# Reordering of the ScalarE and VectorE streams in a two-layer graph kernel: first Relu of a batch, magnitudes, operand splits and normalisation steps

A Trainium2 kernel in raw Bass, reviewed for correctness before it was run.

## The reference

~~~python
import numpy as np
import jax
import jax.numpy as jnp
def _softmax(x, axis=-1):
    return jax.nn.softmax(x, axis=axis)
def _gelu(x):
    return jax.nn.gelu(x, approximate=True)
def _silu(x):
    return jax.nn.silu(x)
def _sigmoid(x):
    return jax.nn.sigmoid(x)
def _layernorm(x, axis=-1, eps=1e-05):
    m = jnp.mean(x, axis=axis, keepdims=True)
    v = jnp.var(x, axis=axis, keepdims=True)
    return (x - m) / jnp.sqrt(v + eps)
def _scatter_add(tgt, idx, src, axis=0):
    return tgt.at[idx].add(src)
def _segment_sum(src, seg, n):
    return jax.ops.segment_sum(src, seg, n)
kernel_name = 'mk_adj_resnorm_d2_adj_r2_579776'
def setup_inputs(seed: int=0):
    np.random.seed(seed)
    _w = jnp.asarray
    def _rec_inputs():
        import jax
        import jax.numpy as jnp
        _gk = jax.random.key(seed)
        x = 7.22e-05 + 1 * jax.random.normal(jax.random.fold_in(_gk, 1), (8, 1024, 256), jnp.float32)
        _w = (1.0 + jnp.arange(1024, dtype=jnp.float32)) ** (-0.5)
        _w = _w / _w.mean()
        _pij = jnp.clip(0.0078125 * _w[:, None] * _w[None, :], 0.0, 1.0)
        _a = jax.random.uniform(jax.random.fold_in(_gk, 2), (8, 1024, 1024)) < _pij
        _a = jnp.logical_or(_a, jnp.swapaxes(_a, -1, -2))
        _a = jnp.logical_or(_a, jnp.eye(1024, dtype=bool))
        _af = _a.astype(jnp.float32)
        _af = _af * jax.random.uniform(jax.random.fold_in(_gk, 3), (8, 1024, 1024), jnp.float32, 0.05, 1)
        adj = _af
        return (x, adj)
    x, adj = _rec_inputs()
    def _L0_gnn_setup():
        import jax, jax.numpy as jnp
        import numpy as np
        key = jax.random.key(seed)
        k1, k2, k3 = jax.random.split(key, 3)
        B, N, F, D = (8, 1024, 256, 256)
        x = jax.random.normal(k1, (B, N, F), dtype=jnp.float32)
        a = jax.random.uniform(k2, (B, N, N), dtype=jnp.float32)
        kernel = jax.random.normal(k3, (F, D), dtype=jnp.float32) * (1.0 / np.sqrt(F))
        return {'x': x, 'a': a, 'kernel': kernel}
    _L0_gnn_all = _L0_gnn_setup()
    _L0_gnn_in = {k: v for k, v in _L0_gnn_all.items() if k in ('kernel',)}
    del _L0_gnn_all
    def _L1_gnn_setup():
        import jax, jax.numpy as jnp
        import numpy as np
        EPS = 1e-06
        key = jax.random.key(seed)
        k1, k2, k3 = jax.random.split(key, 3)
        B, N, F, O = (8, 2048, 256, 256)
        x = jax.random.normal(k1, (B, N, F), dtype=jnp.float32)
        adj = jax.random.uniform(k2, (B, N, N), dtype=jnp.float32)
        W = jax.random.normal(k3, (O, 2 * F), dtype=jnp.float32) * (1.0 / np.sqrt(2 * F))
        return {'x': x, 'adj': adj, 'W': W}
    _L1_gnn_all = _L1_gnn_setup()
    _L1_gnn_in = {k: v for k, v in _L1_gnn_all.items() if k in ('W',)}
    del _L1_gnn_all
    return {'x': x, 'adj': adj, 'L0_gnn_kernel': _L0_gnn_in['kernel'], 'L1_gnn_W': _L1_gnn_in['W']}
def reference(x, adj, L0_gnn_kernel, L1_gnn_W):
    import jax
    import jax.numpy as jnp
    def _L0_gnn_ref(x, a, kernel):
        import jax, jax.numpy as jnp
        import numpy as np
        t = jnp.einsum('bnm,bmf->bnf', a, x)
        out = jnp.einsum('bnf,fd->bnd', t, kernel)
        out = jax.nn.relu(out)
        mask = (jnp.sum((x != 0).astype(jnp.float32), axis=-1, keepdims=True) > 0).astype(jnp.float32)
        return out * mask
    def _L1_gnn_ref(x, adj, W):
        import jax, jax.numpy as jnp
        import numpy as np
        EPS = 1e-06
        deg = jnp.sum(adj, axis=-1, keepdims=True)
        agg = jnp.einsum('bij,bjf->bif', adj, x) / jnp.maximum(deg, EPS)
        cat = jnp.concatenate([x, agg], axis=2)
        out = jnp.einsum('bnf,of->bno', cat, W)
        return jax.nn.relu(out)
    x = _layernorm(x + _L0_gnn_ref(x, adj, L0_gnn_kernel), axis=-1)
    x = _layernorm(x + _L1_gnn_ref(x, adj, L1_gnn_W), axis=-1)
    return x
_drawn_inputs = setup_inputs
def setup_inputs(seed=0):
    import zlib
    import numpy as np
    out = dict(_drawn_inputs(seed))
    spreads = {}
    factors = {}
    for name, (base, spread) in spreads.items():
        noise = np.random.default_rng([zlib.crc32(name.encode()), seed]).standard_normal(out[name].shape)
        drawn = base * np.exp(spread * noise) if base else spread * noise
        out[name] = jnp.asarray(drawn.astype(out[name].dtype))
    for name, factor in factors.items():
        out[name] = (out[name] * factor).astype(out[name].dtype)
    return out
~~~

## The kernel before

This version passed the check below.

~~~python
import concourse.bass as bass
from concourse import mybir
from contextlib import ExitStack
P = 128
def graph_layers(nc: bass.Bass, adjt: bass.AP, x: bass.AP, xt: bass.AP, k0: bass.AP, w1: bass.AP, out: bass.AP):
    fp32, fp16, bf16, u32 = mybir.dt.float32, mybir.dt.float16, mybir.dt.bfloat16, mybir.dt.uint32
    ALU = mybir.AluOpType
    ACT = mybir.ActivationFunctionType
    AX = mybir.AxisListType
    B, T = adjt.shape[0], adjt.shape[1]
    F = x.shape[3]
    FT = F // P
    N = T * P
    LN_EPS = 1e-5
    DEG_EPS = 1e-6
    TOP = 2.0 ** 14
    LEAST = 2.0 ** -59
    EXPONENT = 0x7F800000
    Y_DOWN = 2.0 ** -23
    X1_UP = 2.0 ** 11
    Z_DOWN = 2.0 ** -19
    HALF = T // 2
    AHEAD = 3
    ROWS = [(0,), (1, 2), (3, 4), (5, 6), (7,)] + [()] * 3
    MAGS = [(0, 1), (2,), (3,), (4,), (5,), (6,), (7,), ()]
    Y_AFTER = [(), (0,), (1,), (2,), (3,), (4, 5), (6, 7), ()]
    SPLITS = {1: 0, 3: 1, 5: 2}
    FIRST_SUMS = (0, 2, 3, 5)
    FIRST_MAXIMA = (1, 4, 6, 7)
    BEFORE = 4
    LATE = range(1, 4)
    ctx = ExitStack()
    with ctx:
        def sb(name, shape, dt=fp32):
            return ctx.enter_context(nc.sbuf_tensor(name, shape, dt))
        def ps(name, dt=fp32):
            return [ctx.enter_context(nc.psum_tensor(f"{name}{i}", [P, 512], dt)) for i in range(2)]
        def sem(name):
            return ctx.enter_context(nc.semaphore(name))
        adj_in = sb("adj_in", [P, T, T * P])
        adj_h, adj_l = sb("adj_h", [P, T, T * P], fp16), sb("adj_l", [P, T, T * P], fp16)
        x_in = sb("x_in", [P, T, F])
        xt_in = sb("xt_in", [P, FT, N])
        xt_h, xt_l = sb("xt_h", [P, FT, N], fp16), sb("xt_l", [P, FT, N], fp16)
        k_in, w_in = sb("k_in", [P, FT, F]), sb("w_in", [P, FT, 2 * F])
        k_h, k_l = sb("k_h", [P, FT, F], fp16), sb("k_l", [P, FT, F], fp16)
        w_h, w_l = sb("w_h", [P, FT, 2 * F], fp16), sb("w_l", [P, FT, 2 * F], fp16)
        ident = sb("ident", [P, P], fp16)
        y_h, y_l = sb("y_h", [P, T, F], fp16), sb("y_l", [P, T, F], fp16)
        z_h, z_l = sb("z_h", [P, T, F + 2], fp16), sb("z_l", [P, T, F], fp16)
        rel = sb("rel", [P, 2, F])
        pre0 = sb("pre0", [P, T, F])
        x1 = sb("x1", [P, T, F])
        x1_h, x1_l = sb("x1_h", [P, T, F], fp16), sb("x1_l", [P, T, F], fp16)
        x1t = sb("x1t", [P, 2, 2, FT, P], fp16)
        u = sb("u", [P, T, F])
        v = sb("v", [P, 2, F])
        pre1 = sb("pre1", [P, 2, F])
        res = sb("res", [P, T, F])
        stats = sb("stats", [P, 2, T, 6])
        moments = sb("moments", [P, 2, T, 2])
        std = sb("std", [P, 2, T])
        rstd = sb("rstd", [P, 2, T])
        eps0, eps1 = sb("eps0", [P, 1]), sb("eps1", [P, 1])
        root_first = sb("root_first", [P, 1])
        deg = sb("deg", [P, T])
        rdeg = sb("rdeg", [P, T])
        OF_X, OF_A, OF_W, OF_K = 0, 1, T + 1, T + 2
        mag, top, power, rec, scale, inv = (sb(n, [P, T + 3]) for n in ("mag", "top", "power", "rec", "scale", "inv"))
        def of(tile, first, count=1):
            return tile[:, first:first + count]
        x_s, k_s, w_s = of(scale, OF_X), of(scale, OF_K), of(scale, OF_W)
        deg_least = sb("deg_least", [P, T])
        abs_out = sb("abs_out", [P, 2, T * P], bf16)
        abs_quarter = sb("abs_quarter", [P, N // 2], bf16)
        abs_row = sb("abs_row", [P, 2, F], bf16)
        deg_q, deg_qe = sb("deg_q", [P, 1]), sb("deg_qe", [P, 1])
        row_mag, mask, unmask = sb("row_mag", [P, T]), sb("mask", [P, T]), sb("unmask", [P, T])
        xt_mag, xk_inv = sb("xt_mag", [P, 2 * FT]), sb("xk_inv", [P, 1])
        agg_inv = sb("agg_inv", [P, T])
        agg_ps, uz_ps, y_ps = ps("agg_ps"), ps("uz_ps"), ps("y_ps")
        def x_half(tile, half):
            return tile[:, :, half * N // 2:(half + 1) * N // 2]
        def is_first(b):
            return isinstance(b, int) and b == 0
        def y_banks(b):
            return y_ps + uz_ps
        tr_ps = [ctx.enter_context(nc.psum_tensor(f"tr_ps{i}", [P, 1024], fp16)) for i in range(2)]
        adj_loaded = [sem(f"adj_loaded{i}") for i in range(T)]
        x_loaded, xt_loaded, k_loaded, w_loaded = (sem(f"{n}_loaded") for n in ("x", "xt", "k", "w"))
        xt0_loaded = [sem(f"xt0_loaded{k}") for k in range(FT)]
        stored = [sem(f"stored{i}") for i in range(2)]
        ident_zero, consts = sem("ident_zero"), sem("consts")
        top_ready = sem("top_ready")
        stats_seen, mag_seen = sem("stats_seen"), sem("mag_seen")
        pre0_ready, x1l_ready = sem("pre0_ready"), sem("x1l_ready")
        y_done, agg0_done, agg1_done, tr_done, uz_done = (sem(f"{n}_done") for n in ("y", "agg0", "agg1", "tr", "uz"))
        adj_mag_ready, adjh_ready, xth_ready, kwh_ready = (sem(f"{n}_ready") for n in ("adj_mag", "adjh", "xth", "kwh"))
        yh_ready, zh_ready, u_ready, rel_ready = (sem(f"{n}_ready") for n in ("yh", "zh", "u", "rel"))
        xt_quarter_ready, row_mag_ready = sem("xt_quarter_ready"), sem("row_mag_ready")
        x1h_ready, x1t_ready = sem("x1h_ready"), sem("x1t_ready")
        std_ready = [sem(f"std{n}_ready") for n in range(2)]
        k_mag_ready, w_mag_ready, x_mag_ready = sem("k_mag_ready"), sem("w_mag_ready"), sem("x_mag_ready")
        xt_mag_ready, first_mag_ready = sem("xt_mag_ready"), sem("first_mag_ready")
        scale_step, scale_ready = sem("scale_step"), sem("scale_ready")
        mask_ready, agg_inv_ready, deg_least_ready = sem("mask_ready"), sem("agg_inv_ready"), sem("deg_least_ready")
        kwl_ready, xtl_ready, adjl_ready, yl_ready, zl_ready = (sem(f"{n}_ready") for n in ("kwl", "xtl", "adjl", "yl", "zl"))
        stats_ready = [sem(f"stats{n}_ready") for n in range(2)]
        moments_ready = [sem(f"moments{n}_ready") for n in range(2)]
        rstd_ready = [sem(f"rstd{n}_ready") for n in range(2)]
        x1_ready, deg_ready, rdeg_ready, agg1_free = sem("x1_ready"), sem("deg_ready"), sem("rdeg_ready"), sem("agg1_free")
        xk_inv_ready, unmask_ready, deg_q_ready = sem("xk_inv_ready"), sem("unmask_ready"), sem("deg_q_ready")
        pre1_ready, out_ready = sem("pre1_ready"), sem("out_ready")
        block = ctx.enter_context(nc.Block())
        @block.sync
        def _(sp):
            for h in range(2):
                sp.sem_inc(stored[h], 16)
            sp.dma_start(k_in[:], k0).then_inc(k_loaded, 16)
            for k in range(FT):
                sp.dma_start(xt_in[:, k], xt[0, :, k]).then_inc(xt0_loaded[k], 16)
            for i in range(T):
                sp.dma_start(adj_in[:, i], adjt[0, i]).then_inc(adj_loaded[i], 16)
            sp.dma_start(w_in[:], w1).then_inc(w_loaded, 16)
            sp.dma_start(x_in[:], x[0]).then_inc(x_loaded, 16)
            def load_adj(b, i):
                sp.wait_ge(adjl_ready, (b - 1) * T + i + 1)
                sp.dma_start(adj_in[:, i], adjt[b, i]).then_inc(adj_loaded[i], 16)
            def store_last(b):
                sp.wait_ge(out_ready, (b + 1) * T)
                sp.dma_start(out[b, :, HALF:T], res[:, HALF:T]).then_inc(stored[1], 16)
            def body(b, more):
                sp.wait_ge(xtl_ready, (b + 1) * 2)
                sp.dma_start(xt_in[:], xt[b + 1]).then_inc(xt_loaded, 16)
                for i in range(AHEAD, T):
                    load_adj(b + 1, i)
                sp.wait_ge(pre0_ready, (b + 1) * T)
                sp.dma_start(x_in[:], x[b + 1]).then_inc(x_loaded, 16)
                if more:
                    for i in range(AHEAD):
                        load_adj(b + 2, i)
                store_last(b)
            for i in range(AHEAD):
                load_adj(1, i)
            with sp.Fori(0, B - 2) as b:
                body(b, True)
            body(B - 2, False)
            store_last(B - 1)
            for h in range(2):
                sp.wait_ge(stored[h], 16 * (B + 1))
        @block.gpsimd
        def _(pool):
            nc.gpsimd.memset(ident[:], 0.0).then_inc(ident_zero, 1)
            nc.gpsimd.memset(z_h[:, :, F:F + 2], 1.0).then_inc(consts, 1)
            nc.gpsimd.memset(eps0[:], LN_EPS / X1_UP ** 2).then_inc(consts, 1)
            nc.gpsimd.memset(eps1[:], LN_EPS * X1_UP ** 2).then_inc(consts, 1)
            pool.wait_ge(ident_zero, 1)
            nc.gpsimd.affine_select(out=ident[:], in_=ident[:], compare_op=ALU.not_equal, fill=1.0, base=0,
                                    pattern=[[-1, P]], channel_multiplier=1).then_inc(consts, 1)
            def largest(first, count=1):
                pool.sem_inc(mag_seen, 1)
                nc.gpsimd.partition_all_reduce(of(top, first, count), of(mag, first, count), P,
                                               bass.bass_isa.ReduceOp.max).then_inc(top_ready, 1)
            def largest_data(b):
                pool.wait_ge(adj_mag_ready, (b - 1) * T + len(FIRST_SUMS) + T)
                pool.wait_ge(x_mag_ready, b + 1)
                largest(OF_X, 1 + T)
            def split_x1(b, i):
                pool.wait_ge(x1h_ready, b * T + i + 1)
                nc.gpsimd.tensor_tensor(x1_l[:, i], x1[:, i], x1_h[:, i], ALU.subtract).then_inc(x1l_ready, 1)
            def body(b, more):
                for i in range(T):
                    if more and i == T - 1:
                        largest_data(b + 1)
                    pool.wait_ge(rel_ready, b * T + i + 1)
                    nc.gpsimd.tensor_tensor(pre0[:, i], rel[:, i % 2], x_in[:, i], ALU.add).then_inc(pre0_ready, 1)
                    if i in LATE:
                        split_x1(b, i - 1)
                    if i + 1 not in LATE:
                        split_x1(b, i)
            pool.wait_ge(k_mag_ready, 1)
            largest(OF_K)
            pool.wait_ge(x_mag_ready, 1)
            largest(OF_X)
            pool.wait_ge(adj_mag_ready, sum(i < HALF for i in FIRST_SUMS))
            pool.wait_ge(first_mag_ready, sum(i < HALF for i in FIRST_MAXIMA))
            largest(OF_A, HALF)
            pool.wait_ge(adj_mag_ready, len(FIRST_SUMS))
            pool.wait_ge(first_mag_ready, len(FIRST_MAXIMA))
            pool.wait_ge(w_mag_ready, 1)
            largest(OF_A + HALF, HALF + 1)
            with pool.Fori(0, B - 1) as b:
                body(b, True)
            body(B - 1, False)
        @block.tensor
        def _(pe):
            def project_y(b, i):
                banks = y_banks(b)
                if not (is_first(b) and i < len(banks)):
                    pe.wait_ge(yl_ready, b * T + i + 1 - len(banks))
                if i % HALF == 0:
                    pe.wait_ge(xtl_ready, 2 * b + i // HALF + 1)
                passes = [(xt_h, k_h), (xt_h, k_l), (xt_l, k_h)]
                for k in range(FT):
                    for n, (a, r) in enumerate(passes):
                        last = nc.tensor.matmul(banks[i % len(banks)][:, 0:F], a[:, k, i * P:(i + 1) * P], r[:, k],
                                                start=(k == 0 and n == 0), stop=(k == FT - 1 and n == 2))
                last.then_inc(y_done, 1)
            def aggregate(i, high, low, wide, done, ks=range(T), parts_ready=None, count=0):
                for k in ks:
                    if parts_ready is not None:
                        pe.wait_ge(parts_ready, count + k + 1)
                    at = slice(k * P, (k + 1) * P)
                    nc.tensor.matmul(agg_ps[i % 2][:, 0:wide], adj_h[:, i, at], high[:, k, 0:wide],
                                     start=(k == 0), stop=False)
                    nc.tensor.matmul(agg_ps[i % 2][:, 0:F], adj_h[:, i, at], low[:, k, 0:F], start=False, stop=False)
                    last = nc.tensor.matmul(agg_ps[i % 2][:, 0:wide], adj_l[:, i, at], high[:, k, 0:wide],
                                            start=False, stop=(k == T - 1))
                if k == T - 1:
                    last.then_inc(done, 1)
            def transpose_x1(b, i):
                pe.wait_ge(x1l_ready, b * T + i + 1)
                for n, part in enumerate((x1_h, x1_l)):
                    for k in range(FT):
                        c = (n * FT + k) * P
                        last = nc.tensor.transpose(tr_ps[i % 2][:, c:c + P], part[:, i, k * P:(k + 1) * P], ident[:])
                last.then_inc(tr_done, 1)
            def project_uz(b, i):
                pe.wait_ge(x1t_ready, b * T + i + 1)
                if i == 0:
                    pe.wait_ge(kwl_ready, 2)
                if i >= 2:
                    pe.wait_ge(zl_ready, b * T + i - 1)
                passes = [(0, w_h), (0, w_l), (1, w_h)]
                for k in range(FT):
                    for n, (part, r) in enumerate(passes):
                        last = nc.tensor.matmul(uz_ps[i % 2][:], x1t[:, i % 2, part, k], r[:, k],
                                                start=(k == 0 and n == 0), stop=(k == FT - 1 and n == 2))
                last.then_inc(uz_done, 1)
            def layer0(b, i):
                pe.wait_ge(adjl_ready, b * T + i + 1)
                if i < 2:
                    pe.wait_ge(agg1_free, b * T + i + 1)
                else:
                    pe.wait_ge(rel_ready, b * T + i - 1)
                if i == 0:
                    aggregate(i, y_h, y_l, F, agg0_done, parts_ready=yl_ready, count=b * T)
                else:
                    aggregate(i, y_h, y_l, F, agg0_done)
            def part_of_layer1(b, i, first, end):
                aggregate(i, z_h, z_l, F + 1, agg1_done, range(first, end), parts_ready=zl_ready, count=b * T)
            def layer1(b, i):
                pe.wait_ge(agg1_free, b * T + i + 1)
                aggregate(i, z_h, z_l, F + 1, agg1_done)
            def body(b, more):
                for i in range(T):
                    layer0(b, i)
                    if i >= 2:
                        transpose_x1(b, i - 2)
                    if i >= 3:
                        project_uz(b, i - 3)
                transpose_x1(b, T - 2)
                pe.wait_ge(rel_ready, b * T + T - 1)
                part_of_layer1(b, 0, 0, 4)
                project_uz(b, T - 3)
                pe.wait_ge(rel_ready, b * T + T)
                part_of_layer1(b, 1, 0, 4)
                transpose_x1(b, T - 1)
                project_uz(b, T - 2)
                part_of_layer1(b, 0, 4, 5)
                part_of_layer1(b, 1, 4, 5)
                project_uz(b, T - 1)
                part_of_layer1(b, 0, 5, 7)
                part_of_layer1(b, 1, 5, 7)
                part_of_layer1(b, 0, 7, 8)
                part_of_layer1(b, 1, 7, 8)
                for i in range(1, T):
                    if i >= 2:
                        layer1(b, i)
                    if more:
                        for t in Y_AFTER[i]:
                            project_y(b + 1, t)
            pe.sem_inc(agg1_free, 2)
            pe.wait_ge(kwl_ready, 1)
            for i in range(T):
                project_y(0, i)
            pe.wait_ge(consts, 4)
            with pe.Fori(0, B - 1) as b:
                body(b, True)
            body(B - 1, False)
        @block.scalar
        def _(act):
            def magnitude(b, i, n, before):
                act.wait_ge(adj_loaded[i], 16 * (b + 1))
                if not (is_first(b) and n < 2):
                    act.wait_ge(adj_mag_ready, before + n - 1)
                nc.scalar.activation(abs_out[:, n % 2], adj_in[:, i], ACT.Abs, accum_out=of(mag, OF_A + i)).then_inc(adj_mag_ready, 1)
            def magnitude_first(i):
                magnitude(0, i, FIRST_SUMS.index(i), 0)
            def magnitude_next(b, i):
                magnitude(b, i, i, (b - 1) * T + len(FIRST_SUMS))
            def split_adj(b, i, first=False):
                if not first:
                    act.wait_ge(agg1_done, (b - 1) * T + i + 1)
                nc.scalar.activation(adj_h[:, i], adj_in[:, i], ACT.Copy, scale=of(scale, OF_A + i)).then_inc(adjh_ready, 1)
            def split_x(b, half):
                if half == 0 and not is_first(b):
                    act.wait_ge(scale_ready, BEFORE + b)
                    act.wait_ge(y_done, b * T)
                nc.scalar.activation(x_half(xt_h, half), x_half(xt_in, half), ACT.Copy, scale=x_s).then_inc(xth_ready, 1)
            def split_y(b, i):
                act.wait_ge(y_done, b * T + i + 1)
                nc.scalar.activation(y_h[:, i], y_banks(b)[i % len(y_banks(b))][:, 0:F], ACT.Copy, scale=Y_DOWN).then_inc(yh_ready, 1)
            def root(b, layer, i):
                act.wait_ge(moments_ready[layer], b * T + i + 1)
                nc.scalar.activation(std[:, layer, i:i + 1], moments[:, layer, i, 1:2], ACT.Sqrt,
                                     bias=(eps1 if layer else eps0)[:],
                                     scale=1.0 if layer else 1.0 / X1_UP ** 2).then_inc(std_ready[layer], 1)
            def split_x1(b, i):
                act.wait_ge(x1_ready, b * T + i + 1)
                nc.scalar.activation(x1_h[:, i], x1[:, i], ACT.Copy).then_inc(x1h_ready, 1)
            def row_sum(b, i):
                act.wait_ge(x_loaded, 16 * (b + 1))
                if not (is_first(b) and i < 2):
                    act.wait_ge(row_mag_ready, b * T + i - 1)
                nc.scalar.activation(abs_row[:, i % 2], x_in[:, i], ACT.Abs, accum_out=row_mag[:, i:i + 1]).then_inc(row_mag_ready, 1)
            def take_x1t(b, i):
                act.wait_ge(tr_done, b * T + i + 1)
                nc.scalar.activation(x1t[:, i % 2].rearrange("p a k m -> p (a k m)"), tr_ps[i % 2][:, 0:4 * P],
                                     ACT.Copy).then_inc(x1t_ready, 1)
            def take_uz(b, i):
                act.wait_ge(uz_done, b * T + i + 1)
                nc.scalar.activation(u[:, i], uz_ps[i % 2][:, 0:F], ACT.Copy, scale=of(inv, OF_W)).then_inc(u_ready, 1)
                nc.scalar.activation(z_h[:, i, 0:F], uz_ps[i % 2][:, F:2 * F], ACT.Copy, scale=Z_DOWN).then_inc(zh_ready, 1)
            def store_first(b):
                act.wait_ge(out_ready, b * T + HALF)
                act.dma_start(out[b, :, 0:HALF], res[:, 0:HALF]).then_inc(stored[0], 16)
            def body(b, more):
                for i in range(T):
                    act.wait_ge(agg0_done, b * T + i + 1)
                    if i == 0:
                        act.wait_ge(agg_inv_ready, b + 1)
                    nc.scalar.activation(rel[:, i % 2], agg_ps[i % 2][:, 0:F], ACT.Relu,
                                         scale=agg_inv[:, i:i + 1]).then_inc(rel_ready, 1)
                    if i in LATE:
                        split_x1(b, i - 1)
                    if i >= 2:
                        take_x1t(b, i - 2)
                    if i >= 3:
                        take_uz(b, i - 3)
                    if i:
                        root(b, 0, i)
                    if more:
                        for t in MAGS[i]:
                            magnitude_next(b + 1, t)
                    if i == 0:
                        root(b, 0, i)
                    if i == T - 1:
                        take_x1t(b, T - 2)
                    if i + 1 not in LATE:
                        split_x1(b, i)
                take_uz(b, T - 3)
                take_x1t(b, T - 1)
                if more:
                    split_x(b + 1, 0)
                take_uz(b, T - 2)
                if more:
                    split_x(b + 1, 1)
                take_uz(b, T - 1)
                for i in range(T):
                    if i >= 1:
                        root(b, 1, i - 1)
                    if more:
                        for t in Y_AFTER[i]:
                            split_y(b + 1, t)
                        split_adj(b + 1, i)
                        for t in ROWS[i]:
                            row_sum(b + 1, t)
                    if i == T - 2:
                        store_first(b)
                root(b, 1, T - 1)
            act.wait_ge(consts, 4)
            nc.scalar.activation(root_first[:], eps0[:], ACT.Sqrt)
            act.wait_ge(scale_ready, 1)
            nc.scalar.activation(k_h[:], k_in[:], ACT.Copy, scale=k_s).then_inc(kwh_ready, 1)
            act.wait_ge(xt0_loaded[FT - 1], 16)
            nc.scalar.activation(abs_quarter[:], xt_in[:, FT - 1, N // 2:N], ACT.Abs,
                                 accum_out=xt_mag[:, 2 * FT - 1:2 * FT]).then_inc(xt_quarter_ready, 1)
            magnitude_first(0)
            act.wait_ge(scale_ready, 2)
            split_x(0, 0)
            split_x(0, 1)
            magnitude_first(2)
            magnitude_first(3)
            split_y(0, 0)
            split_y(0, 1)
            act.wait_ge(scale_ready, 3)
            split_adj(0, 0, first=True)
            split_y(0, 2)
            split_y(0, 3)
            magnitude_first(5)
            split_y(0, 4)
            split_y(0, 5)
            split_adj(0, 1, first=True)
            split_y(0, 6)
            split_y(0, 7)
            split_adj(0, 2, first=True)
            split_adj(0, 3, first=True)
            for i in range(T):
                row_sum(0, i)
            act.wait_ge(scale_ready, BEFORE)
            nc.scalar.activation(w_h[:], w_in[:], ACT.Copy, scale=w_s).then_inc(kwh_ready, 1)
            for i in range(HALF, T):
                split_adj(0, i, first=True)
            with act.Fori(0, B - 1) as b:
                body(b, True)
            body(B - 1, False)
        @block.vector
        def _(dve):
            def link(ins, at):
                ins.then_inc(scale_step, 1)
                dve.wait_ge(scale_step, at)
            def scales(n, first, count=1):
                dve.wait_ge(top_ready, n + 1)
                t, p, r = (of(tile, first, count) for tile in (top, power, rec))
                at = n * STEPS
                link(nc.vector.tensor_scalar(r, t, LEAST, None, ALU.max), at + 1)
                link(nc.vector.tensor_scalar(p.bitcast(u32), r.bitcast(u32), EXPONENT, None, ALU.bitwise_and), at + 2)
                link(nc.vector.reciprocal(r, p), at + 3)
                link(nc.vector.tensor_scalar(of(inv, first, count), p, 1.0 / TOP, None, ALU.mult), at + 4)
                nc.vector.tensor_scalar(of(scale, first, count), r, TOP, None, ALU.mult).then_inc(scale_ready, 1)
            STEPS = 4
            def magnitude_first(i):
                dve.wait_ge(adj_loaded[i], 16)
                nc.vector.tensor_reduce(of(mag, OF_A + i), adj_in[:, i], AX.X, ALU.max,
                                        apply_absolute_value=True).then_inc(first_mag_ready, 1)
            def magnitude_x(b, q):
                if is_first(b):
                    dve.wait_ge(xt0_loaded[q // 2], 16)
                else:
                    dve.wait_ge(xt_loaded, 16 * b)
                nc.vector.tensor_reduce(xt_mag[:, q:q + 1], xt_in[:, q // 2, q % 2 * N // 2:(q % 2 + 1) * N // 2], AX.X, ALU.max,
                                        apply_absolute_value=True).then_inc(xt_mag_ready, 1)
            def join_magnitude_x(b):
                dve.wait_ge(xt_mag_ready, (b + 1) * 2 * FT - 1)
                nc.vector.tensor_reduce(of(mag, OF_X), xt_mag[:], AX.X, ALU.max).then_inc(x_mag_ready, 1)
            def split_x(b, half):
                dve.wait_ge(xth_ready, 2 * b + half + 1)
                nc.vector.scalar_tensor_tensor(x_half(xt_l, half), x_half(xt_in, half), x_s, x_half(xt_h, half),
                                               ALU.mult, ALU.subtract).then_inc(xtl_ready, 1)
            def split_adj(b, i):
                dve.wait_ge(adjh_ready, b * T + i + 1)
                nc.vector.scalar_tensor_tensor(adj_l[:, i], adj_in[:, i], of(scale, OF_A + i), adj_h[:, i],
                                               ALU.mult, ALU.subtract).then_inc(adjl_ready, 1)
            def split_y(b, i):
                dve.wait_ge(yh_ready, b * T + i + 1)
                nc.vector.scalar_tensor_tensor(y_l[:, i], y_banks(b)[i % len(y_banks(b))][:, 0:F], Y_DOWN, y_h[:, i],
                                               ALU.mult, ALU.subtract).then_inc(yl_ready, 1)
            def sums(b, layer, i):
                dve.wait_ge((pre0_ready, pre1_ready)[layer], b * T + i + 1)
                nc.vector.bn_stats(stats[:, layer, i], pre1[:, i % 2] if layer else pre0[:, i]).then_inc(stats_ready[layer], 1)
            def variance(b, layer, i):
                dve.wait_ge(stats_ready[layer], b * T + i + 1)
                dve.sem_inc(stats_seen, 1)
                nc.vector.bn_aggr(moments[:, layer, i], stats[:, layer, i]).then_inc(moments_ready[layer], 1)
            def inverse_root(b, layer, i):
                dve.wait_ge(std_ready[layer], b * T + i + 1)
                nc.vector.reciprocal(rstd[:, layer, i:i + 1], std[:, layer, i:i + 1]).then_inc(rstd_ready[layer], 1)
            def norm(b, layer, i):
                dve.wait_ge(rstd_ready[layer], b * T + i + 1)
                if layer and i % HALF == 0:
                    dve.wait_ge(stored[i // HALF], 16 * (b + 1))
                dst, pre, ready = (res[:, i], pre1[:, i % 2], out_ready) if layer else (x1[:, i], pre0[:, i], x1_ready)
                nc.vector.tensor_scalar(dst, pre, moments[:, layer, i, 0:1], rstd[:, layer, i:i + 1],
                                        ALU.subtract, ALU.mult).then_inc(ready, 1)
            def degree(b, i):
                dve.wait_ge(agg1_done, b * T + i + 1)
                nc.vector.tensor_scalar(deg[:, i:i + 1], agg_ps[i % 2][:, F:F + 1], deg_q[:], deg_least[:, i:i + 1],
                                        ALU.mult, ALU.max).then_inc(deg_ready, 1)
            def inverse_degree(b, i):
                dve.wait_ge(deg_ready, b * T + i + 1)
                nc.vector.reciprocal(rdeg[:, i:i + 1], deg[:, i:i + 1]).then_inc(rdeg_ready, 1)
            def divide(b, i):
                dve.wait_ge(rdeg_ready, b * T + i + 1)
                nc.vector.scalar_tensor_tensor(v[:, i % 2], agg_ps[i % 2][:, 0:F], rdeg[:, i:i + 1], u[:, i],
                                               ALU.mult, ALU.add).then_inc(agg1_free, 1)
            def residual(b, i):
                dve.wait_ge(agg1_free, 2 + b * T + i + 1)
                nc.vector.scalar_tensor_tensor(pre1[:, i % 2], v[:, i % 2], 0.0, x1[:, i],
                                               ALU.max, ALU.add).then_inc(pre1_ready, 1)
            def layer_scales(b):
                dve.wait_ge(row_mag_ready, (b + 1) * T)
                nc.vector.tensor_scalar(mask[:], row_mag[:], 0.0, None, ALU.is_gt).then_inc(mask_ready, 1)
                nc.vector.tensor_scalar(xk_inv[:], of(inv, OF_X), of(inv, OF_K), 1.0 / Y_DOWN, ALU.mult, ALU.mult).then_inc(xk_inv_ready, 1)
                dve.wait_ge(mask_ready, b + 1)
                nc.vector.tensor_tensor(unmask[:], of(inv, OF_A, T), mask[:], ALU.mult).then_inc(unmask_ready, 1)
                dve.wait_ge(xk_inv_ready, b + 1)
                dve.wait_ge(unmask_ready, b + 1)
                nc.vector.tensor_scalar(agg_inv[:], unmask[:], xk_inv[:], None, ALU.mult).then_inc(agg_inv_ready, 1)
            def split_z(b, i):
                dve.wait_ge(zh_ready, b * T + i + 1)
                nc.vector.scalar_tensor_tensor(z_l[:, i], uz_ps[i % 2][:, F:2 * F], Z_DOWN, z_h[:, i, 0:F],
                                               ALU.mult, ALU.subtract).then_inc(zl_ready, 1)
            def body(b, more):
                nc.vector.tensor_scalar(deg_least[:], of(scale, OF_A, T), deg_qe[:], None, ALU.mult).then_inc(deg_least_ready, 1)
                for i in range(T):
                    if i + AHEAD < T:
                        split_adj(b, i + AHEAD)
                    sums(b, 0, i)
                    variance(b, 0, i)
                    if i >= 3:
                        split_z(b, i - 3)
                    inverse_root(b, 0, i)
                    norm(b, 0, i)
                    if more and 3 <= i < 3 + 2 * FT:
                        magnitude_x(b + 1, i - 3)
                    if more and i == 2 + 2 * FT:
                        join_magnitude_x(b + 1)
                if more:
                    scales(BEFORE + b, OF_X, 1 + T)
                split_z(b, T - 3)
                split_z(b, T - 2)
                split_z(b, T - 1)
                if more:
                    split_x(b + 1, 0)
                    split_x(b + 1, 1)
                for i in range(T):
                    degree(b, i)
                    if i:
                        variance(b, 1, i - 1)
                    inverse_degree(b, i)
                    if more:
                        for t in Y_AFTER[i - 1] if i else ():
                            split_y(b + 1, t)
                    divide(b, i)
                    if i:
                        inverse_root(b, 1, i - 1)
                    residual(b, i)
                    if i:
                        norm(b, 1, i - 1)
                    sums(b, 1, i)
                    if more and i == T - 2:
                        layer_scales(b + 1)
                    if more and i in SPLITS:
                        split_adj(b + 1, SPLITS[i])
                variance(b, 1, T - 1)
                inverse_root(b, 1, T - 1)
                norm(b, 1, T - 1)
            dve.wait_ge(k_loaded, 16)
            nc.vector.tensor_reduce(of(mag, OF_K), k_in[:], AX.XY, ALU.max, apply_absolute_value=True).then_inc(k_mag_ready, 1)
            scales(0, OF_K)
            for q in range(2 * FT - 1):
                magnitude_x(0, q)
            dve.wait_ge(xt_quarter_ready, 1)
            join_magnitude_x(0)
            dve.wait_ge(kwh_ready, 1)
            nc.vector.scalar_tensor_tensor(k_l[:], k_in[:], k_s, k_h[:], ALU.mult, ALU.subtract).then_inc(kwl_ready, 1)
            scales(1, OF_X)
            magnitude_first(1)
            split_x(0, 0)
            split_x(0, 1)
            split_y(0, 0)
            scales(2, OF_A, HALF)
            split_y(0, 1)
            magnitude_first(4)
            split_y(0, 2)
            split_adj(0, 0)
            split_y(0, 3)
            magnitude_first(6)
            split_y(0, 4)
            split_y(0, 5)
            magnitude_first(7)
            split_y(0, 6)
            split_y(0, 7)
            split_adj(0, 1)
            split_adj(0, 2)
            dve.wait_ge(w_loaded, 16)
            nc.vector.tensor_reduce(of(mag, OF_W), w_in[:], AX.XY, ALU.max, apply_absolute_value=True).then_inc(w_mag_ready, 1)
            scales(3, OF_A + HALF, HALF + 1)
            layer_scales(0)
            dve.wait_ge(scale_ready, BEFORE)
            nc.vector.tensor_scalar(deg_q[:], w_s, Z_DOWN, None, ALU.mult).then_inc(deg_q_ready, 1)
            nc.vector.tensor_scalar(deg_qe[:], w_s, Z_DOWN * DEG_EPS, None, ALU.mult).then_inc(deg_q_ready, 1)
            dve.wait_ge(kwh_ready, 2)
            nc.vector.scalar_tensor_tensor(w_l[:], w_in[:], w_s, w_h[:], ALU.mult, ALU.subtract).then_inc(kwl_ready, 1)
            dve.wait_ge(deg_q_ready, 2)
            with dve.Fori(0, B - 1) as b:
                body(b, True)
            body(B - 1, False)
def kernel(x, adj, L0_gnn_kernel, L1_gnn_W):
    import numpy as np
    import concourse.bacc as bacc
    from concourse.bass_utils import run_bass_kernel_spmd
    x, adj, k0, w1 = (np.asarray(a) for a in (x, adj, L0_gnn_kernel, L1_gnn_W))
    B, N, F = x.shape
    T, FT = N // P, F // P
    arrays = {
        "adjt": adj.reshape(B, T, P, T, P).transpose(0, 1, 4, 3, 2).reshape(B, T, P, T * P),
        "x": x.reshape(B, T, P, F).transpose(0, 2, 1, 3),
        "xt": x.reshape(B, N, FT, P).transpose(0, 3, 2, 1),
        "k0": k0.reshape(FT, P, F).transpose(1, 0, 2),
        "w1": w1.reshape(F, 2, FT, P).transpose(3, 2, 1, 0).reshape(P, FT, 2 * F),
    }
    arrays = {n: np.ascontiguousarray(a) for n, a in arrays.items()}
    nc = bacc.Bacc("TRN2", target_bir_lowering=False, num_devices=1)
    aps = {n: nc.dram_tensor(n, a.shape, mybir.dt.from_np(a.dtype), kind="ExternalInput").ap() for n, a in arrays.items()}
    out = nc.dram_tensor("out", (B, P, T, F), mybir.dt.float32, kind="ExternalOutput").ap()
    graph_layers(nc, aps["adjt"], aps["x"], aps["xt"], aps["k0"], aps["w1"], out)
    result = run_bass_kernel_spmd(nc, [arrays], core_ids=[0]).results[0]["out"]
    return np.ascontiguousarray(result.transpose(0, 2, 1, 3)).reshape(B, N, F)
~~~

## The change

The change shortens the critical path between batches without altering any arithmetic. The first layer-0 Relu of the next batch is issued at the end of the current batch's ScalarE body, ahead of the last layer-1 square root. Magnitude sums and square roots trade places for row tiles 1 and 2, and the two halves of the next batch's `xt` split are moved around the last `take_uz` work. On VectorE, the normalisation chain now goes ahead of `split_adj` and `deg_least`, and `sums` for layer 1 is issued before the previous tile's `norm`.

~~~diff
--- before.py
+++ after.py
@@ -21,9 +21,10 @@
     Z_DOWN = 2.0 ** -19
     HALF = T // 2
     AHEAD = 3
     ROWS = [(0,), (1, 2), (3, 4), (5, 6), (7,)] + [()] * 3
-    MAGS = [(0, 1), (2,), (3,), (4,), (5,), (6,), (7,), ()]
+    MAGS = [(0,), (1,), (2, 3), (4,), (5,), (6,), (7,), ()]
+    SUMS_LATER = 3
     Y_AFTER = [(), (0,), (1,), (2,), (3,), (4, 5), (6, 7), ()]
     SPLITS = {1: 0, 3: 1, 5: 2}
     FIRST_SUMS = (0, 2, 3, 5)
     FIRST_MAXIMA = (1, 4, 6, 7)
@@ -334,40 +335,43 @@
                 nc.scalar.activation(z_h[:, i, 0:F], uz_ps[i % 2][:, F:2 * F], ACT.Copy, scale=Z_DOWN).then_inc(zh_ready, 1)
             def store_first(b):
                 act.wait_ge(out_ready, b * T + HALF)
                 act.dma_start(out[b, :, 0:HALF], res[:, 0:HALF]).then_inc(stored[0], 16)
+            def relu(b, i):
+                act.wait_ge(agg0_done, b * T + i + 1)
+                if i == 0:
+                    act.wait_ge(agg_inv_ready, b + 1)
+                nc.scalar.activation(rel[:, i % 2], agg_ps[i % 2][:, 0:F], ACT.Relu,
+                                     scale=agg_inv[:, i:i + 1]).then_inc(rel_ready, 1)
             def body(b, more):
                 for i in range(T):
-                    act.wait_ge(agg0_done, b * T + i + 1)
-                    if i == 0:
-                        act.wait_ge(agg_inv_ready, b + 1)
-                    nc.scalar.activation(rel[:, i % 2], agg_ps[i % 2][:, 0:F], ACT.Relu,
-                                         scale=agg_inv[:, i:i + 1]).then_inc(rel_ready, 1)
+                    if i:
+                        relu(b, i)
                     if i in LATE:
                         split_x1(b, i - 1)
                     if i >= 2:
                         take_x1t(b, i - 2)
                     if i >= 3:
                         take_uz(b, i - 3)
-                    if i:
+                    if i >= SUMS_LATER:
                         root(b, 0, i)
                     if more:
                         for t in MAGS[i]:
                             magnitude_next(b + 1, t)
-                    if i == 0:
+                    if i < SUMS_LATER:
                         root(b, 0, i)
                     if i == T - 1:
                         take_x1t(b, T - 2)
                     if i + 1 not in LATE:
                         split_x1(b, i)
                 take_uz(b, T - 3)
-                take_x1t(b, T - 1)
                 if more:
                     split_x(b + 1, 0)
+                take_x1t(b, T - 1)
                 take_uz(b, T - 2)
+                take_uz(b, T - 1)
                 if more:
                     split_x(b + 1, 1)
-                take_uz(b, T - 1)
                 for i in range(T):
                     if i >= 1:
                         root(b, 1, i - 1)
                     if more:
@@ -377,8 +381,10 @@
                         for t in ROWS[i]:
                             row_sum(b + 1, t)
                     if i == T - 2:
                         store_first(b)
+                if more:
+                    relu(b + 1, 0)
                 root(b, 1, T - 1)
             act.wait_ge(consts, 4)
             nc.scalar.activation(root_first[:], eps0[:], ACT.Sqrt)
             act.wait_ge(scale_ready, 1)
@@ -411,8 +417,9 @@
             act.wait_ge(scale_ready, BEFORE)
             nc.scalar.activation(w_h[:], w_in[:], ACT.Copy, scale=w_s).then_inc(kwh_ready, 1)
             for i in range(HALF, T):
                 split_adj(0, i, first=True)
+            relu(0, 0)
             with act.Fori(0, B - 1) as b:
                 body(b, True)
             body(B - 1, False)
         @block.vector
@@ -501,30 +508,30 @@
                 dve.wait_ge(zh_ready, b * T + i + 1)
                 nc.vector.scalar_tensor_tensor(z_l[:, i], uz_ps[i % 2][:, F:2 * F], Z_DOWN, z_h[:, i, 0:F],
                                                ALU.mult, ALU.subtract).then_inc(zl_ready, 1)
             def body(b, more):
-                nc.vector.tensor_scalar(deg_least[:], of(scale, OF_A, T), deg_qe[:], None, ALU.mult).then_inc(deg_least_ready, 1)
                 for i in range(T):
-                    if i + AHEAD < T:
-                        split_adj(b, i + AHEAD)
                     sums(b, 0, i)
                     variance(b, 0, i)
                     if i >= 3:
                         split_z(b, i - 3)
                     inverse_root(b, 0, i)
                     norm(b, 0, i)
+                    if i == 0:
+                        nc.vector.tensor_scalar(deg_least[:], of(scale, OF_A, T), deg_qe[:], None, ALU.mult).then_inc(deg_least_ready, 1)
+                    if i + AHEAD < T:
+                        split_adj(b, i + AHEAD)
                     if more and 3 <= i < 3 + 2 * FT:
                         magnitude_x(b + 1, i - 3)
                     if more and i == 2 + 2 * FT:
                         join_magnitude_x(b + 1)
                 if more:
                     scales(BEFORE + b, OF_X, 1 + T)
                 split_z(b, T - 3)
+                if more:
+                    split_x(b + 1, 0)
                 split_z(b, T - 2)
                 split_z(b, T - 1)
-                if more:
-                    split_x(b + 1, 0)
-                    split_x(b + 1, 1)
                 for i in range(T):
                     degree(b, i)
                     if i:
                         variance(b, 1, i - 1)
@@ -535,11 +542,13 @@
                     divide(b, i)
                     if i:
                         inverse_root(b, 1, i - 1)
                     residual(b, i)
+                    sums(b, 1, i)
                     if i:
                         norm(b, 1, i - 1)
-                    sums(b, 1, i)
+                    elif more:
+                        split_x(b + 1, 1)
                     if more and i == T - 2:
                         layer_scales(b + 1)
                     if more and i in SPLITS:
                         split_adj(b + 1, SPLITS[i])
~~~

## The check

The check is the build for the chip, then a run in the instruction-level simulator with its race detector on. The run must end, and the outputs must be finite and agree with the reference within bounds. The ways it can end:

A. it passes
B. a data race: two accesses to the same memory (SBUF, PSUM or DRAM) that nothing orders, a PSUM bank conflict among them
C. a semaphore race: a wait that different increments can meet, or an increment or clear that is not ordered with a wait and can change what the wait sees
D. deadlock or hang: instructions wait on each other for ever, whether the build finds the cycle, the simulator stops, or the run times out
E. NaN or inf turns up in an output or on the way
F. wrong values: finite, but they differ from the reference by more than the check allows
G. a read of memory that was never written or still holds another tile's data, or an access out of bounds
H. the build refuses the kernel: no space, an operand or instruction that the hardware rules do not allow, or a check of the builder such as low-precision accumulation
I. the chip stops the program with an error

## The review, before the run

Only ScalarE (ACT) and VectorE (DVE) change order. SP, PE and Pool keep their streams, so the questions are lost ordering, cycles and counts.

**Moved `relu(b + 1, 0)`.** This place deserves the least trust.
- Count: `relu(0, 0)` runs in the prologue, tiles 1..7 in each body, and `relu(b + 1, 0)` in each of the B-1 looped trips. That is 8 per batch in the old order, so the `rel_ready` thresholds on PE and Pool still mean the same tiles.
- PSUM: `layer0(b+1, 0)` waits for `agg1_free` at (b+1)T+1. With the initial 2, that means `divide(b, 6)` has left `agg_ps[0]`. `layer0(b+1, 2)` waits for `rel_ready` before it reuses the bank.
- `rel[:, 0]` was last read by Pool for tile 6. ACT passed `root(b, 0, 6)` earlier, and that chain runs through `moments_ready`, `stats_ready` and `pre0_ready`. Within a batch, `root(b, 0, i)` still precedes `relu(b, i+2)` for every i, including i < `SUMS_LATER`.
- Pool reads `x_in` with no wait of its own. `row_sum(b+1, ...)` waits for `x_loaded` on ACT before this Relu, so `rel_ready` carries that order.
- Cycle: ACT now waits for PE before `root(b, 1, 7)`. PE needs `yl_ready` (b+1)T+8, which DVE supplies at i=7 from `Y_AFTER[6]`. It also needs `split_adj(b+1, 0)` (i=1) and `divide(b, 6)`. `agg_inv_ready` comes from `layer_scales(b+1)` at i=6, after ACT's last `row_sum` at its i=4. DVE first needs `root(b, 1, 7)` after all of these. No cycle.

**Later `split_adj(b, i + AHEAD)`.** Tile 3 now follows `norm(b, 0, 0)`, and tile 7 follows `norm(b, 0, 4)`.
- `layer0(b, j)` for j ≥ 3 therefore depends on `norm(b, 0, j-3)`, whose Relu belongs to an earlier PE tile.
- ACT at i=2 runs magnitudes 2 and 3 before `root(b, 0, 2)`. Magnitude 3 needs `load_adj(b+1, 3)`, which needs `split_adj(b, 3)`, which needs only `root(b, 0, 0)`.
- Magnitude 7 at i=6 needs DVE i=4, hence `take_uz(b, 1)` and `root(b, 0, 4)`, both at ACT i=4.
- `MAGS` names 0..7 once each, in order, ending at i=6. Pool's `largest_data` threshold bT+4+T is met before its tile 7.

**`split_x` halves.**
- ACT's half 0 needs `scales(BEFORE + b)`, issued on DVE after its first loop. That loop needs nothing after ACT's i=7.
- `take_x1t(b, 7)` reuses `x1t[:, 1]` and still follows `take_uz(b, 5)`, which proves `project_uz(b, 5)` has finished.
- DVE's `split_z(b, 5)` precedes its half 0, so `project_uz(b, 7)` gets `zl_ready` bT+6. Half 1 at DVE i=0 comes well before `project_y(b+1, 4)` needs it.
- PE may read half 0 while half 1 is written. The columns are disjoint, and the passing prologue already had that overlap.
- SP reloads `xt_in` only after `xtl_ready` (b+2)·2.

**`deg_least`.** It reads `scale` before `scales(BEFORE + b)` overwrites it and is written before any `degree` of the batch. No instruction waits for `deg_least_ready`, as before. Later DVE increments reach PE, and `agg1_done` returns the order to DVE.

**`sums(b, 1, i)` before `norm(b, 1, i-1)`.** They use opposite halves of `pre1`. `residual(b, i+1)` reuses the older half after `norm(b, 1, i-1)` and a wait on `divide(b, i+1)`, which is issued later still. `stats_ready[1]`, `rstd_ready[1]` and `out_ready` keep their order.

**Other checks.**
- `uz_ps`: adjacent `take_uz(b, 6)` and `take_uz(b, 7)` use different banks, and `split_z` waits for `zh_ready`.
- `tr_ps`: `split_x1(b, i)` still follows `take_x1t(b, i-2)` on ACT.
- Last batch: with `more` false no Relu for batch B is issued, and `relu(B-1, 0)` came from the last looped trip.
- Shapes, dtypes, scales and formulas are unchanged; no new uninitialised read appears.

Chances: A 92%, B 3%, C 1%, D 2%, E 0.3%, F 0.7%, G 0.3%, H 0.5%, I 0.2%.

Forecast: A

## The result

The version passed the check.

## An earlier try

An earlier version of this change failed with a data race:

~~~text
PsumBankConflict: PSUM bank conflict (core 0): DVE READ(uz_ps0) and the earlier Activation READ(uz_ps0) both use PSUM bank 2, partitions 0-31, and nothing orders them: the earlier instruction is Activation instruction #52 and engine DVE is only synchronized with Activation instructions through #51. Two engines may not access one 2048-byte PSUM bank within the same 32-partition quadrant at the same time, reads included and whether or not their bytes overlap (here partitions 0-127 on Activation and 0-127 on DVE): the bank is one single-ported RAM per partition and the hardware does not arbitrate. On trn2 the NEFF runs to completion and NRT reports TRAINIUM_NC_ERROR_TYPE_PSUM_COLLISION (NRT_EXEC_COMPLETED_WITH_ERR, code 1004), a colliding read can return corrupted data and a colliding Activation or DVE write is mostly dropped; measured for every pairing of a PE write, an Activation read or write and a DVE read or write in one block, clean across quadrants and across banks. Order the two with a semaphore wait, or put them on different banks. (neuron-cc's scheduler fences such pairs, in a pass concourse does not run; Tile serializes the accesses to each PSUM bank.)
[cut]
~~~

From that version to this one:

~~~diff
--- before.py
+++ after.py
@@ -331,8 +331,8 @@
                                      ACT.Copy).then_inc(x1t_ready, 1)
             def take_uz(b, i):
                 act.wait_ge(uz_done, b * T + i + 1)
+                nc.scalar.activation(u[:, i], uz_ps[i % 2][:, 0:F], ACT.Copy, scale=of(inv, OF_W)).then_inc(u_ready, 1)
                 nc.scalar.activation(z_h[:, i, 0:F], uz_ps[i % 2][:, F:2 * F], ACT.Copy, scale=Z_DOWN).then_inc(zh_ready, 1)
-                nc.scalar.activation(u[:, i], uz_ps[i % 2][:, 0:F], ACT.Copy, scale=of(inv, OF_W)).then_inc(u_ready, 1)
             def store_first(b):
                 act.wait_ge(out_ready, b * T + HALF)
                 act.dma_start(out[b, :, 0:HALF], res[:, 0:HALF]).then_inc(stored[0], 16)
~~~

## Which parts matter

Each of these was run through the same check:

- the change without its part at lines 505 to 515 (from `nc.vector.tensor_scalar(deg_least[:], of(scale, OF_A, T), deg_qe[:], N`) of the kernel before: passed the check

## Why

**The `uz_ps` banks decide between the two runs.** `take_uz` reads one bank twice, first into `u`, then into `z_h`, and only the second read carries `zh_ready`. `split_z` waits for `dve.wait_ge(zh_ready, b * T + i + 1)` before VectorE reads that bank. Both ScalarE reads are then behind the wait.

The earlier try had the two activations the other way round. `zh_ready` was raised while the `u` read still lay ahead, and nothing that `split_z` waited for covered that read. The tool says so: "DVE is only synchronized with Activation instructions through #51" while the other reader is #52. The bytes differ (columns 0..F-1 against F..2F-1), but the message counts the whole bank, reads included. The printed diff between the tries changes only this order, so it accounts for the fix.

**The early `relu(b + 1, 0)`.** It waits for `agg0_done` and `agg_inv_ready`.
- PE can finish that aggregate because `split_y(b + 1, 6)` and `(b + 1, 7)` precede the Relu on ScalarE, at `Y_AFTER[6]`. On VectorE their low halves come at i=7, before the wait for `root(b, 1, 7)`.
- `agg1_free` at (b+1)T+1 means, with the initial 2, that `divide(b, 6)` has finished with `agg_ps[0]`.
- `rel[:, 0]` is free because ScalarE passed `root(b, 0, 6)`, whose `moments_ready` goes back through `pre0_ready` to Pool's read.
- Had the Relu stood ahead of those `split_y` calls, ScalarE would have waited for an aggregate that needs its own later work: a deadlock (not run).
- Without the `more` guard, the last body would wait for an `agg0_done` count that PE never reaches (not run).
- `relu(0, 0)` in the prologue keeps `rel_ready` at eight per batch. Without it every threshold would stand for the wrong tile (not run).

**The `split_x` halves.** On ScalarE, half 1 now follows `take_uz(b, 7)`. That needs `project_uz(b, 7)`, which waits for `zl_ready` at bT+6, raised by `split_z(b, 5)`. On VectorE `split_z(b, 5)` precedes both `split_x` calls, so the wait for half 1 closes no cycle. If VectorE waited for half 1 before `split_z(b, 5)`, ScalarE, PE and VectorE would wait in a ring (not run).

**`sums` before `norm` in layer 1.** They read opposite halves of `pre1`, and `residual(b, i + 1)`, which overwrites the older half, still comes after `norm(b, 1, i - 1)` and a wait on `divide(b, i + 1)`, which is issued later still.

**`deg_least` and `split_adj`.** The run without lines 505 to 515 passed, so correctness does not need this move. The move is safe as well: tile 3 now needs `norm(b, 0, 0)`, and nothing on that path needs `layer0(b, 3)`.

The evidence does not test the other moves one by one, nor show whether any of them saves time. The tool text of the earlier try is cut, so it does not show whether other faults were reported there.

## On a chip

The PSUM skill page says that two engines reading one bank and quadrant together raise a collision error and can return wrong data, so on a chip the order of these reads rests on `zh_ready` marking the end of both ScalarE reads; that page supports this with strict FIFO on ScalarE and with engine-attached increments firing on completion. The Vector engine page says that program order alone does not make a same-engine read-after-write safe, and `deg_least_ready` is never waited for, so that operand rests on waits for later VectorE increments, such as VectorE's own wait for `stats_ready[0]` at i=1. No chip run is shown.

## The review in hindsight

The forecast was right. The deciding step was tracing `relu(b + 1, 0)` through `yl_ready`, `agg1_free` and `agg_inv_ready`, and finding every supplier ahead of the point where VectorE needs `root(b, 1, 7)`. The `split_z(b, 5)` step ruled out another possible ring.

One item was thin. The review says "adjacent `take_uz(b, 6)` and `take_uz(b, 7)` use different banks, and `split_z` waits for `zh_ready`." It does not say which of the two ScalarE reads of a bank raises `zh_ready`. The conclusion holds here because the `z_h` activation is second, but the same sentence would have fitted the earlier try, which raced. Reading both lines of `take_uz` and asking which read comes last would have told the two apart before any run.

## What to carry to other kernels

When an engine reads one PSUM bank more than once before another engine reads it, check that what the other engine waits for covers the last of those reads, not only an earlier one; disjoint columns do not help, since the PSUM skill page and the tool message both count the bank per quadrant, reads included. When two instructions inside a helper are swapped, look at which of them carries the increment that another engine waits for. A change can be free of value errors and still race through such a swap.
